# A change to a kernel

A Trainium2 kernel in raw Bass. Each change is traced through the code before it is run; then its result is given, and at the end why.

## The inputs

From the reference program:

~~~python
kernel_name = 'mk_decoder_postln_d2_seqx_r4_d4b7d4'
~~~

The reference program's inputs, by name, type and shape:

~~~text
x: float32 [2, 1024, 256]
ctx_1024: float32 [2, 154, 256]
L0_attn_Wqkv: float32 [768, 256]
L0_attn_Wout: float32 [256, 256]
L0_ffn_W_r: float32 [256, 256]
L0_ffn_W_k: float32 [256, 256]
L0_ffn_W_v: float32 [256, 256]
L0_ffn_mu_r: float32 [256]
L0_ffn_mu_k: float32 [256]
L1_attn_gate_W: float32 [2304, 256]
L1_attn_value_W: float32 [256, 256]
L1_attn_gamma: float32 [256]
L1_attn_beta: float32 [256]
L1_ffn_input_patterns: float32 [2048, 256]
L1_ffn_process_input_weights: float32 [1024, 2048]
L1_ffn_process_values: float32 [1024, 128]
L1_ffn_output_input_weights: float32 [2048, 128]
L1_ffn_output_patterns: float32 [2048, 256]
~~~

## The kernel

This version passes the check below. Parts that the changes do not touch are left out, as marked.

~~~python
from contextlib import ExitStack
import concourse.bass as bass
# ... lines 3 to 8 stand in the diff
P = 128
SHIFTS = (0, -32, -16, -4, -1, 1, 4, 16, 32)
HALO = 32
BIG = 1e30
EPS = 1e-5
def decoder(nc, x, ctx_in, w_qkv, w_out, w_r, w_k, w_v, mu_r, mu_k, gate_w, value_w, gamma, beta,
            in_pat, proc_w, proc_v, out_w, out_pat, out, wave_d, wave_r, upto=99):
    B, L, D = x.shape
    TOK = B * L
    NT = TOK // P
    NG = 4
    G = TOK // NG
    TB = L // P
# ... lines 22 to 31 left out
    NIN, NPROC, NOUT, DPV = in_pat.shape[0], proc_w.shape[0], out_w.shape[0], proc_v.shape[1]
    KIN, KPROC, KOUT = max(NIN // 8, 64), max(NPROC // 8, 32), max(NOUT // 8, 64)
    with ExitStack() as top:
        block_stack = ExitStack()
        def sb(stack, name, shape, dt=F32):
            return stack.enter_context(nc.sbuf_tensor(name, shape, dt))
        def sem(name):
            return top.enter_context(nc.semaphore(name))
        X = sb(top, "X", [P, NT, D])
        XT = [sb(top, f"XT{i}", [P, 2, TOK]) for i in range(2)]
        ident = sb(top, "ident", [P, P])
        ones = sb(top, "ones", [P, P])
        nhalf = sb(top, "nhalf", [P, 4])
        bigt = sb(top, "bigt", [P, C * B * T * W // P // 8])
        res = sb(top, "res", [P, 2, 4, D])
# ... lines 47 to 50 left out
        ctxA = [sb(top, f"ctxA{b}", [P, D]) for b in range(B)]
        ctxB = [sb(top, f"ctxB{b}", [P, D]) for b in range(B)]
        ctxBB = sb(top, "ctxBB", [P, D])
# ... lines 54 to 59 left out
        wsT = sb(a_mem, "wsT", [P, 5, 2, D])
# ... lines 61 to 78 left out
        oT = sb(at_mem, "oT", [P, 2, TOK])
# ... lines 80 to 118 left out
        w_mem.close()
        p_mem = ExitStack()
        tmpa = sb(p_mem, "tmpa", [P, L])
# ... lines 122 to 156 stand in the diff
        M = [PS[:, 2 + i, :] for i in range(6)]
        ld_wq, ld_ws, ld_wg, ld_ctx, ld_vec = (sem(n) for n in ("ld_wq", "ld_ws", "ld_wg", "ld_ctx", "ld_vec"))
        ld_x = [sem(f"ld_x{g}") for g in range(NG)]
        consts = sem("consts")
        tp_done, tp_out = sem("tp_done"), sem("tp_out")
        dv = sem("dv")
        q_mm, q_sb, k_mm, k_sb, v_mm, v_sb = (sem(n) for n in ("q_mm", "q_sb", "k_mm", "k_sb", "v_mm", "v_sb"))
        s_mm, s_sub, w_exp, nd_mm, o_sb = (sem(n) for n in ("s_mm", "s_sub", "w_exp", "nd_mm", "o_sb"))
        par_ok = sem("par_ok")
        NL = range(1, 7)
        pm = [None] + [sem(f"pm{n}") for n in NL]
        rs = [None] + [sem(f"rs{n}") for n in NL]
        vr = [None] + [sem(f"vr{n}") for n in NL]
        sd = [None] + [sem(f"sd{n}") for n in NL]
        xo = [None] + [sem(f"xo{n}") for n in NL]
# ... lines 172 to 174 left out
        vv_mm, vv_sb, halo, g_mm, g_sig, g_mul, acc_sb, at_mm, at_rd = (
            sem(n) for n in ("vv_mm", "vv_sb", "halo", "g_mm", "g_sig", "g_mul", "acc_sb", "at_mm", "at_rd"))
        wt_half, k_free, c_zero, big_ok = sem("wt_half"), sem("k_free"), sem("c_zero"), sem("big_ok")
        a_ok, sq_sb, c2_sb, d_mm, d_max, d_rt, dw_fill, big_st, dw_st, dw_ld = (
            sem(n) for n in ("a_ok", "sq_sb", "c2_sb", "d_mm", "d_max", "d_rt", "dw_fill", "big_st", "dw_st", "dw_ld"))
        w_init, w_min, w_row, w_edge = (sem(n) for n in ("w_init", "w_min", "w_row", "w_edge"))
        rw_st = [sem(f"rw_st{i}") for i in range(-(-T // 16))]
        rrA_ld, rrB_ld, pad_ok, z_ok, io_f, z_mm, p_ok = (
            sem(n) for n in ("rrA_ld", "rrB_ld", "pad_ok", "z_ok", "io_f", "z_mm", "p_ok"))
        chased = [sem(f"chased{b}") for b in range(B)]
# ... lines 185 to 194 stand in the diff
        TP_E = TP_X1 + NT
        TP_X2 = TP_E + NT
# ... lines 197 to 206 stand in the diff
            n = min(T, t0 + STEP) - t0
            STORES[t0] = 2 * B if (t0 + 1) % RING + n > RING else B
        def stored(eng, t):
            eng.wait_ge(rw_st[t // STEP], 16 * STORES[t // STEP * STEP])
        block = block_stack.enter_context(nc.Block())
        def rows(w):
            return w.rearrange("(r p) c -> p r c", p=P)
        @block.sync
        def _(sp):
# ... lines 216 to 248 left out
            for b in range(B):
# ... lines 250 to 252 left out
                sp.dma_start(skewed(wave_d, b, P, SB_), chunks(Drow[32 * b:32 * b + SB_, 2, :])).then_inc(dw_st, 16)
            sp.wait_ge(dw_st, 64)
            sp.wait_ge(dw_fill, 1)
# ... lines 256 to 261 stand in the diff
                sp.wait_ge(w_row, t1)
                for b in range(B):
                    s0 = (t0 + 1) % RING
# ... lines 265 to 270 left out
                if t0 < tA <= t1:
# ... lines 272 to 274 left out
                    for b in range(B):
                        sp.dma_start(chunks(Rc[:, b, 1:L + 1]), skewed(wave_r, b, 0, P)).then_inc(rrA_ld, 16)
                        sp.dma_start(chunks(Rp[1:P, b, 1:L + 1]), skewed(wave_r, b, 0, P - 1)).then_inc(rrA_ld, 16)
            for s0 in range(0, T, STEP):
                sp.wait_ge(rw_st[s0 // STEP], 16 * STORES[s0])
            for b in range(B):
                q0 = 32 * b
                sp.dma_start(chunks(Rc[q0:q0 + SB_, 2, 1:L + 1]), skewed(wave_r, b, P, SB_)).then_inc(rrB_ld, 16)
                sp.dma_start(chunks(Rp[q0:q0 + SB_, 2, 1:L + 1]), skewed(wave_r, b, P - 1, SB_)).then_inc(rrB_ld, 16)
            if upto <= 5:
                sp.wait_ge(xo[5], NT)
# ... lines 286 to 294 stand in the diff
                if n >= 3:
                    sp.wait_ge(pw_used, n - 2)
                sp.dma_start(pwt[:, n % 3, :], rows(proc_w)[:, n % NP_, :]).then_inc(ld_pw[n % 3], 16)
            for g in range(NG):
                sp.wait_ge(xo[6], 4 * g + 4)
                sp.dma_start(ot[:, 4 * g:4 * g + 4, :], X[:, 4 * g:4 * g + 4, :]).then_inc(out_st, 16)
            sp.wait_ge(out_st, 16 * NG)
# ... lines 302 to 313 left out
        def _(pool):
# ... lines 315 to 352 left out
            nc.gpsimd.iota(Zi[0:1, 0:2, :], pattern=[[1, 2 * L]], base=0, channel_multiplier=0).then_inc(io_f, 1)
            nc.gpsimd.memset(zrow[:, :, S:S + 1], float(2 * (L - 1))).then_inc(io_f, 1)
# ... lines 355 to 359 left out
            for g in range(NG):
                inv_std(vr[5], sd[5], g)
# ... lines 362 to 373 stand in the diff
        @block.scalar
        def _(act):
            def pair(i):
                return TP[i % 2][:, 0:2 * P].rearrange("p (k c) -> p k c", k=2)
            def tp_copy(i, dst, n=P):
                act.wait_ge(tp_done, i + 1)
                nc.scalar.copy(dst, pair(i)[:, :, 0:n]).then_inc(tp_out, 1)
            def x_copy(first, buf, t):
                tp_copy(first + t, XT[buf][:, :, P * t:P * t + P])
# ... lines 383 to 403 left out
            for t in range(NT + 2):
                if t < NT:
# ... lines 406 to 408 left out
                    nc.scalar.activation(Et[:, t % 4, :], M[4 + t % 2][:, 0:S], ACT.Exp, scale=float(D) ** -0.5,
                                         bias=nmx[:, t:t + 1], accum_out=ssum[:, t:t + 1]).then_inc(l_exp, 1)
# ... lines 411 to 434 left out
            for u in range(8):
                c, g = u // NG, u % NG
                act.wait_ge(vv_mm, u + 1)
                c0 = HALO + (g % 2) * G
# ... lines 439 to 446 left out
            for t in range(NT):
                x_copy(TP_X4, 0, t)
                if t % 4 == 3:
                    g = t // 4
                    act.wait_ge(tp_out, TP_X4 + t + 1)
                    for k in range(2):
                        nc.scalar.activation(XT[1][:, k, G * g:G * g + G], XT[0][:, k, G * g:G * g + G], ACT.Square).then_inc(sq_sb, 1)
            for u in range(2 * NG):
                g, r = u // 2, u % 2
                b, h = g // 2, g % 2
                act.wait_ge(d_max, u + 1)
# ... lines 458 to 498 stand in the diff
                if i >= 2:
                    pe.wait_ge(tp_out, i - 1)
                nc.tensor.transpose(TP[i % 2][0:lo.shape[1], 0:n], lo, ident[0:n, 0:n])
                nc.tensor.transpose(TP[i % 2][0:hi.shape[1], P:P + n], hi, ident[0:n, 0:n]).then_inc(tp_done, 1)
            def turn_tile(i, src, n=P):
                turn(i, src[:, 0:P], src[:, P:2 * P], n)
            def accumulate(dst, parts, sem_=None):
                for i, (a, b_) in enumerate(parts):
                    last = nc.tensor.matmul(dst, a, b_, start=i == 0, stop=i == len(parts) - 1)
                if sem_ is not None:
                    last.then_inc(sem_, 1)
# ... lines 510 to 549 left out
            for q in range(9):
# ... lines 551 to 558 left out
                if q >= 1:
# ... lines 560 to 562 left out
                    for j in range(4):
# ... lines 564 to 568 left out
                        last = nc.tensor.matmul(M[5][r, :], halves[:, :, :].rearrange("p h d -> p (h d)"),
                                                Wx[:, u % 8, :], start=True, stop=True)
                    last.then_inc(nd_mm, 1)
                    side_jobs(q - 1)
            for t in range(NT):
                pe.wait_ge(o_sb, 2 * (t // 4) + 2)
# ... lines 575 to 581 stand in the diff
                for t in range(NT):
                    pe.wait_ge(xo[n], t + 1)
                    turn_tile(first + t, X[:, t, :])
            turn_x(TP_X1, 1)
            for t in range(NT + 3):
                if t < NT:
                    pe.wait_ge(tp_out, TP_X1 + t + 1)
# ... lines 589 to 640 left out
            def turn_mixed(g):
                pe.wait_ge(acc_sb, 2 * g + 2)
                pe.wait_ge(at_rd, 4 * g) if g else None
                for j in range(4):
                    for c in range(2):
                        c0 = 256 * (j % 2) + P * c
                        last = nc.tensor.transpose(M[4 + j // 2][:, c0:c0 + P], acc[:, g % 2, c, P * j:P * j + P], ident[:, :])
# ... lines 648 to 663 left out
            pe.wait_ge(tp_out, TP_X4 + NT)
            for u in range(2 * NG):
# ... lines 666 to 668 left out
                if u >= 4:
                    pe.wait_ge(d_max, u - 3)
                q0, n = (0, P) if r == 0 else (32 * b, SB_)
                cols = slice(0, P) if r == 0 else slice(P, S)
# ... lines 673 to 678 stand in the diff
                for n, (i0, cnt_) in enumerate(((0, P), (P, SB_))):
                    q0 = 0 if n == 0 else 32 * b
                    for e in range(2):
                        last = nc.tensor.matmul(M[b][q0:q0 + cnt_, 2 * n + e:2 * n + e + 1], zrow[:, b, i0 + e:i0 + e + cnt_],
                                                ones[0:1, 0:1], start=True, stop=True)
                last.then_inc(z_mm, 1)
            for t in range(NT):
                b, c0 = t // TB, P * (t % TB)
                pe.wait_ge(p_ok, 2 * b + 2)
# ... lines 688 to 744 stand in the diff
            def tick(ins):
                ins.then_inc(dv, 1)
                steps[0] += 1
            def settle(but=0):
                dve.wait_ge(dv, steps[0] - but)
# ... lines 750 to 758 left out
            def norm(n, g, summed):
                if g >= 2:
                    dve.wait_ge(xo[n], 4 * g - 4)
                elif g == 0 and n >= 2:
                    dve.wait_ge(xo[n - 1], NT)
                for j in range(4):
                    summed(4 * g + j, res[:, g % 2, j, :]).then_inc(rs[n], 1)
                dve.wait_ge(rs[n], 4 * g + 4)
                moments(lambda j: res[:, g % 2, j, :], vr[n], g)
            def apply(n, g):
                dve.wait_ge(sd[n], g + 1)
                for j in range(4):
                    t = 4 * g + j
                    V.tensor_scalar(X[:, t, :], res[:, g % 2, j, :], mv[:, t, 0:1], rstd[:, t:t + 1],
                                    ALU.subtract, ALU.mult).then_inc(xo[n], 1)
            def plus_x(n):
                def summed(t, dst):
                    dve.wait_ge(pm[n], t + 1)
                    return V.tensor_tensor(dst, M[t % 4][:, 0:D], X[:, t, :], ALU.add)
                return summed
# ... lines 779 to 821 left out
            for g in range(NG):
                norm(1, g, plus_x(1))
                if g:
                    apply(1, g - 1)
            apply(1, NG - 1)
            if upto < 2:
                return
            for t in range(NT):
                dve.wait_ge(l_mm, t + 1)
                tick(V.tensor_reduce(mx[:, t:t + 1], M[4 + t % 2][:, 0:S], AX.X, ALU.max))
# ... lines 832 to 838 stand in the diff
                        tick(V.reciprocal(rsum[:, s:s + 1], ssum[:, s:s + 1]))
                        settle()
                        return V.scalar_tensor_tensor(out=dst, in0=M[s % 4][:, 0:D], scalar=rsum[:, s:s + 1], in1=X[:, s, :], op0=ALU.mult, op1=ALU.add)
                    norm(2, g, summed)
                    if g:
                        apply(2, g - 1)
# ... lines 845 to 853 left out
            for n in range(2):
                for b in range(B):
                    dve.wait_ge(tp_out, TP_X2 + TB * b + TB)
                    c0 = L * b
# ... lines 858 to 862 left out
                    for k in range(2):
                        dst = (mixT if n == 0 else XT[0])[:, k, c0:c0 + L]
# ... lines 865 to 908 left out
            for g in range(NG):
                b, h = g // 2, g % 2
                for c in range(2):
                    for n in range(NSH):
# ... lines 913 to 915 left out
                        dst = acc[:, g % 2, c, :] if n == 0 else pr[:, u % 4, :]
# ... lines 917 to 923 left out
                    V.tensor_tensor(acc[:, g % 2, c, :], acc[:, g % 2, c, :], pr[:, u % 4, :], ALU.add).then_inc(acc_sb, 1)
                    if c == 0 and g >= 1:
                        mixed_norm(g - 1)
            mixed_norm(NG - 1)
            if upto < 5:
                return
# ... lines 930 to 936 stand in the diff
                settle()
            tick(V.scalar_tensor_tensor(out=adump[:, :], in0=ctxBB[:, :], scalar=1.0, in1=ctxBB[:, :], op0=ALU.mult, op1=ALU.mult,
                                        accum_out=aa[:, 2:3]))
            settle()
            V.memset(Mw[:, :, :], 0.0).then_inc(c2_sb, 2)
            for u in range(2 * NG):
# ... lines 943 to 972 left out
            for n, k in enumerate((2, 0, 1)):
# ... lines 974 to 979 left out
                settle()
                tick(V.tensor_tensor(tmpa[:, :], tmpa[:, :], tmpb[:, :], ALU.mult))
                settle()
                if n:
                    dve.wait_ge(z_ok, n)
# ... lines 985 to 990 stand in the diff
                tick(V.tensor_copy(zcol[32 * b:32 * b + SB_, 2 + b, :], M[b][32 * b:32 * b + SB_, 2:4]))
                settle()
                for k in (b, 2 + b):
                    if b or k > 1:
                        dve.wait_ge(p_ok, 2 * b + (1 if k > 1 else 0))
                    tick(V.tensor_scalar(tmpa[:, :], iota2[:, :], zcol[:, k, 0:1], None, ALU.is_ge))
                    settle()
# ... lines 998 to 1083 stand in the diff
        "L1_ffn_process_input_weights", "L1_ffn_process_values", "L1_ffn_output_input_weights", "L1_ffn_output_patterns"]
def build(nc, arrays_of, upto=99):
    args = [nc.dram_tensor(f"in_{n}", a.shape, F32, kind="ExternalInput").ap() for n, a in arrays_of.items()]
    out = nc.dram_tensor("out_0", arrays_of["x"].shape, F32, kind="ExternalOutput").ap()
# ... lines 1088 to 1100 left out
~~~

## The check

Each version is built for the chip and then run in the instruction-level simulator with its race detector on. The run must end, and the outputs must be finite and agree with the reference within bounds. A version can fail by a data race, a semaphore race, a deadlock, NaN or inf, wrong values, a read of memory that it has not written, or a refusal by the build. The simulator fills memory that was never written with NaN and refuses most reads of bytes that still belong to an earlier tile. The race detector takes semaphore waits and drains, with what follows from them, as order. Queue order serves between TensorE's matmuls and transposes, except in the row-tile case below; on another engine it does not order a compute instruction's write after an earlier compute instruction's read, whatever the distance. It also counts as data races, when nothing orders them, two engines on one PSUM bank and 32-partition quadrant, reads included; two matmuls from different row tiles of one tiling mode into one bank and quadrant; and two Pool instructions in which different Q7 cores both read or both write the same 16 partitions, the cores being counted from each operand's start partition. A wait on an engine's compute instruction covers its earlier compute instructions. Most reads of SBUF or PSUM bytes last written under another tensor's name are refused, padding included.

## Change 1, to the kernel above

~~~diff
--- before.py
+++ after.py
@@ -3,6 +3,7 @@
 from concourse import mybir
 F32 = mybir.dt.float32
 I32 = mybir.dt.int32
+BF16 = mybir.dt.bfloat16
 ALU = mybir.AluOpType
 ACT = mybir.ActivationFunctionType
 AX = mybir.AxisListType
@@ -122,35 +123,38 @@
         tmpb = sb(p_mem, "tmpb", [P, L])
         Zf = sb(p_mem, "Zf", [P, L])
         Pm = sb(p_mem, "Pm", [P, 4, L])
+        owT = sb(p_mem, "owT", [P, NOUT])
+        pv = sb(p_mem, "pv", [P, NPROC // P, DPV])
+        op = sb(p_mem, "op", [P, NOUT // P, D])
+        pwt = sb(p_mem, "pwt", [P, 3, NIN])
         p_mem.close()
         b_mem.close()
+        ipraw = XT[1][:, :, :].rearrange("p k t -> p (k t)").rearrange("p (r c) -> p r c", c=D)
+        ipT = XT[0]
+        owraw = res[:, :, :, :].rearrange("p a j c -> p (a j c)").rearrange("p (r c) -> p r c", c=DPV)
         c_mem = ExitStack()
-        ipraw = sb(c_mem, "ipraw", [P, NIN // P, D])
-        ipT = sb(c_mem, "ipT", [P, 2, NIN])
-        owraw = sb(c_mem, "owraw", [P, NOUT // P, DPV])
-        owT = sb(c_mem, "owT", [P, NOUT])
-        pv = sb(c_mem, "pv", [P, NPROC // P, DPV])
-        op = sb(c_mem, "op", [P, NOUT // P, D])
-        acts = sb(c_mem, "acts", [P, B, 16])
-        lt = sb(c_mem, "lt", [P, P])
-        gt = sb(c_mem, "gt", [P, P])
-        row = sb(c_mem, "row", [P, NIN])
-        dg = sb(c_mem, "dg", [P, 2, 4, P])
-        ddump = sb(c_mem, "ddump", [P, 2, 2, P])
-        mact = sb(c_mem, "mact", [P, 16])
+        acts = sb(c_mem, "acts", [P, B, 16, 2])
+        mact = sb(c_mem, "mact", [P, B, 16])
+        before = sb(c_mem, "before", [P, P])
+        after = sb(c_mem, "after", [P, P])
+        ones_h = sb(c_mem, "ones_h", [P, P], BF16)
+        row = sb(c_mem, "row", [P, B, NIN])
+        row2 = sb(c_mem, "row2", [P, NPROC])
+        krow = sb(c_mem, "krow", [P, NIN])
+        CR = 4
+        less = sb(c_mem, "less", [P, CR, NIN], BF16)
+        tied = sb(c_mem, "tied", [P, CR, P], BF16)
+        cdump = sb(c_mem, "cdump", [P, 2, NIN], BF16)
+        cnt = sb(c_mem, "cnt", [P, 3, NPROC // P])
+        msk = sb(c_mem, "msk", [P, NPROC // P])
         wt = sb(c_mem, "wt", [P, 8])
-        cdump = sb(c_mem, "cdump", [P, 2, NIN])
-        cnt = sb(c_mem, "cnt", [P, 4, 16])
-        rank = sb(c_mem, "rank", [P, 2, 16])
-        msk = sb(c_mem, "msk", [P, 16])
+        pacc = sb(c_mem, "pacc", [P, 8])
+        pact = sb(c_mem, "pact", [P, 8])
+        pex = sb(c_mem, "pex", [P, 8])
+        sc = sb(c_mem, "sc", [P, 4])
+        agg = sb(c_mem, "agg", [P, 1])
+        oact = sb(c_mem, "oact", [P, B, 16])
         kept = sb(c_mem, "kept", [P, 16])
-        pwt = sb(c_mem, "pwt", [P, 3, NIN])
-        pacc = sb(c_mem, "pacc", [P, 8])
-        pact = sb(c_mem, "pact", [P, 16])
-        pex = sb(c_mem, "pex", [P, 8])
-        sc = sb(c_mem, "sc", [P, 8])
-        agg = sb(c_mem, "agg", [P, 1])
-        oact = sb(c_mem, "oact", [P, 16])
         c_mem.close()
         PS = top.enter_context(nc.psum_tensor("PS", [P, 8, 512], F32))
         TP = [PS[:, i, :] for i in range(2)]
@@ -185,10 +189,11 @@
         ld_ip, ld_ow, ld_pv, ld_op = sem("ld_ip"), sem("ld_ow"), sem("ld_pv"), sem("ld_op")
         ld_pw = [sem(f"ld_pw{i}") for i in range(3)]
         pw_used = sem("pw_used")
-        a_mm, a_gelu, dg_ok, bc_mm, bc_out, p_pre, p_act, c_ok = (
-            sem(n) for n in ("a_mm", "a_gelu", "dg_ok", "bc_mm", "bc_out", "p_pre", "p_act", "c_ok"))
-        e_arg, e_ok, wt_ok, tot_mm, agg_ok, oa_mm, oa_act, ko_ok, f_mm = (
-            sem(n) for n in ("e_arg", "e_ok", "wt_ok", "tot_mm", "agg_ok", "oa_mm", "oa_act", "ko_ok", "f_mm"))
+        ow_t, ow_sb, a_mm, a_gelu, m_ok, bc_mm, bc_out, row2_free, kept_ok = (
+            sem(n) for n in ("ow_t", "ow_sb", "a_mm", "a_gelu", "m_ok", "bc_mm", "bc_out", "row2_free", "kept_ok"))
+        cmp_ok, rank_mm, p_pre, p_act, c_ok, e_arg, e_ok, wt_ok, tot_mm, agg_ok, oa_mm, oa_act, kc_mm, ko_ok, f_mm = (
+            sem(n) for n in ("cmp_ok", "rank_mm", "p_pre", "p_act", "c_ok", "e_arg", "e_ok", "wt_ok", "tot_mm", "agg_ok",
+                             "oa_mm", "oa_act", "kc_mm", "ko_ok", "f_mm"))
         out_st = sem("out_st")
         TP_WQ, TP_X0, TP_CTX, TP_WS, TP_WG = 0, 6, 22, 26, 36
         TP_X1 = TP_WG + 2 * NSH
@@ -197,10 +202,30 @@
         TP_X3 = TP_X2 + NT
         TP_X4 = TP_X3 + NT
         TP_IP = TP_X4 + NT
-        TP_OW = TP_IP + NIN // P
-        TP_X5 = TP_OW + NOUT // P // 2
+        TP_X5 = TP_IP + NIN // P
         SIDE = [range(0, 4), range(4, 9), range(9, 14), range(14, 19), range(19, 24), range(24, 28), range(28, 32), range(0)]
         NP_ = NPROC // P
+        NQ = NIN // P
+        assert NOUT == NIN
+        def items(g):
+            return [("new", 4 * g + j) for j in range(4)] + [("old", h) for h in range(g)]
+        ITEMS = [(g, it) for g in range(4) for it in items(g)]
+        OPS = [4 if kind == "old" else 2 if q % 4 == 3 else 3 for _, (kind, q) in ITEMS]
+        ROWS = ([("in", 0, g) for g in range(4)] + [("in", 1, g) for g in range(3)] + [("proc", 0, g) for g in range(2)]
+                + [("in", 1, 3)] + [("out", 0, g) for g in range(4)] + [("proc", 1, g) for g in range(2)]
+                + [("out", 1, g) for g in range(4)])
+        BEHIND = {u: [] for u in range(B * NQ)}
+        BEHIND[0] += [("turn", t) for t in range(TB, TB + 4)]
+        BEHIND[2] += [("turn", t) for t in range(TB + 4, NT)]
+        for n, (b, g) in enumerate((b, g) for b in range(B) for g in range(4)):
+            if 4 * n + 5 < B * NQ:
+                BEHIND[4 * n + 5].append(("row", ("in", b, g)))
+                todo = [("rank", b, i) for i, (g_, _) in enumerate(ITEMS) if g_ == g]
+                for k in range(4):
+                    part = todo[2 * k:2 * k + 2]
+                    BEHIND.setdefault(4 * n + 6 + k, [])
+                    BEHIND[4 * n + 6 + k] += part
+        PROC_AT = 29
         STEP = 16
         STORES = {}
         for t0 in range(0, T, STEP):
@@ -256,6 +281,10 @@
             for b in range(B):
                 sp.dma_start(Dw[32 * b + 1:32 * b + 1 + C, :, :].rearrange("p t w -> p (t w)"),
                              wave_d[b * C:(b + 1) * C].rearrange("p t w -> p (t w)")).then_inc(dw_ld, 16)
+            sp.wait_ge(d_mm, 2 * NG)
+            sp.dma_start(ipraw, rows(in_pat)).then_inc(ld_ip, 16)
+            sp.wait_ge(xo[4], NT)
+            sp.dma_start(owraw, rows(out_w)).then_inc(ld_ow, 16)
             tA = P + SKEW * (C - 1)
             for t0 in list(range(0, T, STEP)):
                 t1 = min(T, t0 + STEP)
@@ -286,9 +315,6 @@
                 sp.dma_start(ot, X[:, :, :]).then_inc(out_st, 16)
                 sp.wait_ge(out_st, 16)
                 return
-            sp.wait_ge(pm[5], NT)
-            sp.dma_start(ipraw[:, :, :], rows(in_pat)).then_inc(ld_ip, 16)
-            sp.dma_start(owraw[:, :, :], rows(out_w)).then_inc(ld_ow, 16)
             sp.dma_start(pv[:, :, :], rows(proc_v)).then_inc(ld_pv, 16)
             sp.dma_start(op[:, :, :], rows(out_pat)).then_inc(ld_op, 16)
             for n in range(B * NP_):
@@ -362,12 +388,13 @@
             if upto < 6:
                 return
             pool.wait_ge(pm[5], NT)
-            nc.gpsimd.memset(lt[:, :], 1.0).then_inc(c_ok, 1)
-            nc.gpsimd.memset(gt[:, :], 1.0).then_inc(c_ok, 1)
-            pool.wait_ge(c_ok, 2)
-            nc.gpsimd.affine_select(out=lt[:, :], in_=lt[:, :], compare_op=ALU.is_gt, fill=0.0, base=0,
+            nc.gpsimd.memset(before[:, :], 1.0).then_inc(c_ok, 1)
+            nc.gpsimd.memset(after[:, :], 1.0).then_inc(c_ok, 1)
+            nc.gpsimd.memset(ones_h[:, :], 1.0).then_inc(c_ok, 1)
+            pool.wait_ge(c_ok, 3)
+            nc.gpsimd.affine_select(out=before[:, :], in_=before[:, :], compare_op=ALU.is_gt, fill=0.0, base=0,
                                     pattern=[[-1, P]], channel_multiplier=1).then_inc(c_ok, 1)
-            nc.gpsimd.affine_select(out=gt[:, :], in_=gt[:, :], compare_op=ALU.is_gt, fill=0.0, base=0,
+            nc.gpsimd.affine_select(out=after[:, :], in_=after[:, :], compare_op=ALU.is_gt, fill=0.0, base=0,
                                     pattern=[[1, P]], channel_multiplier=-1).then_inc(c_ok, 1)
             for g in range(NG):
                 inv_std(vr[6], sd[6], g)
@@ -458,41 +485,61 @@
                 q0, n = (0, P) if r == 0 else (32 * b, SB_)
                 dst = Drow[q0:q0 + n, b if r == 0 else 2, G * h:G * h + G]
                 nc.scalar.activation(dst, dst, ACT.Sqrt).then_inc(d_rt, 1)
+            for r in range(NIN // P):
+                tp_copy(TP_IP + r, ipT[:, :, P * r:P * r + P])
             act.wait_ge(io_f, 5)
             walk_back(act, nc.scalar.copy, 0)
             if upto < 6:
                 return
-            for r in range(NIN // P):
-                tp_copy(TP_IP + r, ipT[:, :, P * r:P * r + P])
-            for r in range(NOUT // P // 2):
-                tp_copy(TP_OW + r, owT[:, 2 * P * r:2 * P * r + 2 * P].rearrange("p (k c) -> p k c", k=2))
-            for t in range(NT):
+            for t in range(TB):
                 x_copy(TP_X5, 1, t)
-            for u in range(B * 16):
-                act.wait_ge(a_mm, u + 1)
-                both = PS[:, 2 + 2 * (u % 2):4 + 2 * (u % 2), :]
-                nc.scalar.activation(both, both, ACT.Gelu,
-                                     accum_out=acts[:, u // 16, u % 16:u % 16 + 1]).then_inc(a_gelu, 1)
-            def spread_copy(base, n):
-                for i in range(n):
-                    act.wait_ge(bc_mm, base + i + 1)
-                    nc.scalar.copy(row[:, 512 * i:512 * i + 512], M[(base + i) % 2]).then_inc(bc_out, 1)
-            for b in range(B):
-                o = 14 * b
-                act.wait_ge(k_free, 4 * b) if b else None
-                spread_copy(o, 4)
-                act.wait_ge(k_free, 4 * b + 1)
-                spread_copy(o + 4, 4)
+            def row_copy(what):
+                s = ROWS.index(what)
+                kind, b, g = what
+                act.wait_ge(bc_mm, s + 1)
+                if kind == "out":
+                    act.wait_ge(kept_ok, b + 1)
+                if kind == "proc" and b:
+                    act.wait_ge(row2_free, b)
+                dst = row2[:, 512 * g:512 * g + 512] if kind == "proc" else row[:, b, 512 * g:512 * g + 512]
+                nc.scalar.copy(dst, TP[0]).then_inc(bc_out, 1)
+            def proc_gelu(b):
                 act.wait_ge(p_pre, b + 1)
-                nc.scalar.activation(pact[:, 0:NP_], pacc[:, :], ACT.Gelu).then_inc(p_act, 1)
-                act.wait_ge(k_free, 4 * b + 2)
-                spread_copy(o + 8, 2)
+                nc.scalar.activation(pact[:, :], pacc[:, :], ACT.Gelu).then_inc(p_act, 1)
+            def behind(job):
+                if job[0] == "turn":
+                    x_copy(TP_X5, 1, job[1])
+                elif job[0] == "row":
+                    row_copy(job[1])
+            def proc_exp(b):
                 act.wait_ge(e_arg, b + 1)
-                nc.scalar.activation(pex[:, :], pact[:, 0:NP_], ACT.Exp, bias=sc[:, 1:2]).then_inc(e_ok, 1)
+                nc.scalar.activation(pex[:, :], pact[:, :], ACT.Exp, bias=sc[:, 1:2]).then_inc(e_ok, 1)
+            def out_gelu(b):
                 act.wait_ge(oa_mm, b + 1)
-                nc.scalar.activation(oact[:, :], M[2][:, 0:16], ACT.Gelu).then_inc(oa_act, 1)
-                act.wait_ge(k_free, 4 * b + 3)
-                spread_copy(o + 10, 4)
+                nc.scalar.activation(oact[:, b, :], TP[1][:, 16:16 + NQ], ACT.Gelu).then_inc(oa_act, 1)
+            for u in range(B * NQ):
+                b, q = u // NQ, u % NQ
+                for h in range(2):
+                    act.wait_ge(a_mm, 2 * u + h + 1)
+                    nc.scalar.activation(M[h], M[h], ACT.Gelu, accum_out=acts[:, b, q, h:h + 1]).then_inc(a_gelu, 1)
+                for job in BEHIND[u]:
+                    behind(job)
+                if u == PROC_AT:
+                    proc_gelu(0)
+                    for g in range(2):
+                        row_copy(("proc", 0, g))
+            row_copy(("in", 1, 3))
+            proc_exp(0)
+            out_gelu(0)
+            for g in range(4):
+                row_copy(("out", 0, g))
+            proc_gelu(1)
+            for g in range(2):
+                row_copy(("proc", 1, g))
+            proc_exp(1)
+            out_gelu(1)
+            for g in range(4):
+                row_copy(("out", 1, g))
         @block.tensor
         def _(pe):
             def turn(i, lo, hi, n=P):
@@ -575,7 +622,7 @@
                 pe.wait_ge(s_sub, 32)
                 if t >= 4:
                     pe.wait_ge(rs[1], t - 3)
-                accumulate(M[t % 4][:, 0:D], [(XT[0][:, k, P * t:P * t + P] if False else oT[:, k, P * t:P * t + P], wsT[:, 0, k, :]) for k in range(2)], pm[1])
+                accumulate(M[t % 4][:, 0:D], [(oT[:, k, P * t:P * t + P], wsT[:, 0, k, :]) for k in range(2)], pm[1])
             if upto < 2:
                 return
             def turn_x(first, n):
@@ -673,6 +720,15 @@
                 accumulate(M[u % 4][q0:q0 + n, :],
                            [(ctx2[b][:, k, cols], XT[0][:, k, G * g:G * g + G]) for k in range(2)]
                            + [(ones[:, 0:n], XT[1][:, k, G * g:G * g + G]) for k in range(2)], d_mm)
+            pe.wait_ge(ld_ip, 16)
+            for r in range(NIN // P):
+                turn_tile(TP_IP + r, ipraw[:, r, :])
+            pe.wait_ge(ld_ow, 16)
+            pe.wait_ge(d_max, 2 * NG)
+            for k in range(4):
+                for j in range(4):
+                    last = nc.tensor.transpose(M[2 + k][:, P * j:P * j + P], owraw[:, 4 * k + j, :], ident[:, :])
+                last.then_inc(ow_t, 1)
             for b in range(B):
                 pe.wait_ge(chased[b], S)
                 pe.wait_ge(io_f, 3)
@@ -688,57 +744,126 @@
                 if t >= 4:
                     pe.wait_ge(rs[5], t - 3)
                 else:
-                    pe.wait_ge(p_ok, 4)
-                accumulate(M[t % 4][:, 0:D], [(Pm[:, b, c0:c0 + P], ctxA[b][:, :]), (Pm[:, 2 + b, c0:c0 + P], ctxBB[:, :])], pm[5])
+                    pe.wait_ge(ow_sb, 4)
+                accumulate(M[2 + t % 4][:, 0:D], [(Pm[:, b, c0:c0 + P], ctxA[b][:, :]), (Pm[:, 2 + b, c0:c0 + P], ctxBB[:, :])], pm[5])
             if upto < 6:
                 return
-            pe.wait_ge(ld_ip, 16)
-            for r in range(NIN // P):
-                turn_tile(TP_IP + r, ipraw[:, r, :])
-            pe.wait_ge(ld_ow, 16)
-            for r in range(NOUT // P // 2):
-                turn(TP_OW + r, owraw[:, 2 * r, :], owraw[:, 2 * r + 1, :])
-            turn_x(TP_X5, 5)
-            pe.wait_ge(tp_out, TP_X5 + NT)
-            for u in range(B * 16):
-                b, q = u // 16, u % 16
-                if u >= 2:
-                    pe.wait_ge(a_gelu, u - 1)
-                for h in range(2):
-                    accumulate(M[2 * (u % 2) + h], [(ipT[:, k, P * q:P * q + P], XT[1][:, k, L * b + G * h:L * b + G * h + G]) for k in range(2)],
-                               a_mm if h else None)
-            pe.wait_ge(a_gelu, B * 16)
-            def spread(base, n):
-                for i in range(n):
-                    pe.wait_ge(dg_ok, 4 * (base + i + 1))
-                    if base + i >= 2:
-                        pe.wait_ge(bc_out, base + i - 1)
+            def turn_x5(t):
+                pe.wait_ge(xo[5], t + 1)
+                turn_tile(TP_X5 + t, X[:, t, :])
+            for t in range(TB):
+                turn_x5(t)
+            def make_row(what):
+                s = ROWS.index(what)
+                kind, b, g = what
+                if kind == "in":
+                    pe.wait_ge(m_ok, 4 * b + g + 1)
+                    vals = mact[:, b, :]
+                elif kind == "proc":
+                    pe.wait_ge(p_act, b + 1)
+                    vals = pact[:, :]
+                else:
+                    pe.wait_ge(oa_act, b + 1)
+                    vals = oact[:, b, :]
+                if s:
+                    pe.wait_ge(bc_out, s)
+                else:
+                    pe.wait_ge(tp_out, TP_X5 + NT)
+                for j in range(4):
+                    v = vals[:, 4 * g + j:4 * g + j + 1]
+                    last = nc.tensor.transpose(TP[0][:, P * j:P * j + P],
+                                               bass.AP(tensor=v.tensor, offset=v.offset, ap=[v.ap[0], [0, P]]), ident[:, :])
+                last.then_inc(bc_mm, 1)
+            def rank(c, i):
+                g, (kind, q) = ITEMS[i]
+                n = len(ITEMS) * c + i
+                pe.wait_ge(cmp_ok, sum(OPS) * c + sum(OPS[:i + 1]))
+                if i == 0:
+                    if c:
+                        pe.wait_ge(kept_ok, c)
+                    else:
+                        pe.wait_ge(rs[5], NT)
+                        pe.wait_ge(c_ok, 5)
+                if kind == "new":
+                    for k in range(g + 1):
+                        nc.tensor.matmul(M[2 + k], ones_h[:, :], less[:, n % CR, 512 * k:512 * k + 512],
+                                         start=q == 4 * k, stop=q == NQ - 1 and k < g)
+                    last = nc.tensor.matmul(M[2 + g][:, P * (q % 4):P * (q % 4) + P], ones_h[:, :], tied[:, n % CR, :],
+                                            start=False, stop=False)
+                else:
                     for j in range(4):
-                        last = nc.tensor.matmul(M[(base + i) % 2][:, P * j:P * j + P], ones[:, :], dg[:, (base + i) % 2, j, :], start=True, stop=True)
-                    last.then_inc(bc_mm, 1)
-            pe.wait_ge(ld_pv, 16)
-            pe.wait_ge(ld_op, 16)
-            for b in range(B):
-                o = 14 * b
-                spread(o, 4)
-                spread(o + 4, 4)
-                spread(o + 8, 2)
+                        last = nc.tensor.matmul(M[2 + g], ones_h[:, :], less[:, n % CR, 512 * j:512 * j + 512],
+                                                start=False, stop=j == 3 and i == len(ITEMS) - 1)
+                last.then_inc(rank_mm, 1)
+            def behind(job):
+                if job[0] == "turn":
+                    turn_x5(job[1])
+                elif job[0] == "row":
+                    make_row(job[1])
+                else:
+                    rank(job[1], job[2])
+            def aggregate(b):
                 pe.wait_ge(wt_ok, b + 1)
-                nc.tensor.matmul(M[3][:, 0:NP_], ones[:, :], wt[:, :], start=True, stop=True)
+                if b:
+                    pe.wait_ge(ko_ok, b)
+                nc.tensor.matmul(TP[1][:, 0:NP_], ones[:, :], wt[:, :], start=True, stop=True)
                 for r in range(NP_):
-                    last = nc.tensor.matmul(M[4][:, 0:1], pv[:, r, :], wt[:, r:r + 1], start=r == 0, stop=r == NP_ - 1)
+                    last = nc.tensor.matmul(TP[1][:, 8:9], pv[:, r, :], wt[:, r:r + 1], start=r == 0, stop=r == NP_ - 1)
                 last.then_inc(tot_mm, 1)
                 pe.wait_ge(agg_ok, b + 1)
-                for q in range(16):
-                    last = nc.tensor.matmul(M[2][:, q:q + 1], owT[:, P * q:P * q + P], agg[:, :], start=True, stop=True)
+                for q in range(NQ):
+                    last = nc.tensor.matmul(TP[1][:, 16 + q:17 + q], owT[:, P * q:P * q + P], agg[:, :], start=True, stop=True)
                 last.then_inc(oa_mm, 1)
-                spread(o + 10, 4)
+            def rank_group(c, g):
+                for i, (g_, _) in enumerate(ITEMS):
+                    if g_ == g:
+                        rank(c, i)
+            def output(b):
+                pe.wait_ge(kept_ok, 2 + b + 1)
+                for q in range(NQ):
+                    last = nc.tensor.transpose(TP[1][:, 32 + q:33 + q], krow[0:1, P * q:P * q + P], ident[0:1, 0:1])
+                last.then_inc(kc_mm, 1)
                 pe.wait_ge(ko_ok, b + 1)
-                for q in range(16):
+                for q in range(NQ):
                     a = kept[:, q:q + 1]
-                    last = nc.tensor.matmul(M[5][:, 256 * b:256 * b + 256], bass.AP(tensor=a.tensor, offset=a.offset, ap=[a.ap[0], [0, P]]),
-                                            op[:, q, :], start=q == 0, stop=q == 15)
+                    last = nc.tensor.matmul(M[b][:, 0:D], bass.AP(tensor=a.tensor, offset=a.offset, ap=[a.ap[0], [0, P]]),
+                                            op[:, q, :], start=q == 0, stop=q == NQ - 1)
                 last.then_inc(f_mm, 1)
+            for u in range(B * NQ):
+                b, q = u // NQ, u % NQ
+                if q == 0:
+                    pe.wait_ge(tp_out, TP_X5 + TB * b + TB)
+                for h in range(2):
+                    if u:
+                        pe.wait_ge(a_gelu, 2 * u + h - 1)
+                    accumulate(M[h], [(ipT[:, k, P * q:P * q + P], XT[1][:, k, L * b + G * h:L * b + G * h + G]) for k in range(2)], a_mm)
+                for job in BEHIND[u]:
+                    behind(job)
+                if u == PROC_AT:
+                    for g in range(2):
+                        make_row(("proc", 0, g))
+            for u in range(B * NQ, max(BEHIND) + 1):
+                for job in BEHIND[u]:
+                    behind(job)
+            pe.wait_ge(a_gelu, 2 * B * NQ)
+            make_row(("in", 1, 3))
+            rank_group(1, 3)
+            pe.wait_ge(ld_pv, 16)
+            aggregate(0)
+            for g in range(4):
+                make_row(("out", 0, g))
+            for g in range(4):
+                rank_group(2, g)
+            for g in range(2):
+                make_row(("proc", 1, g))
+            pe.wait_ge(ld_op, 16)
+            output(0)
+            aggregate(1)
+            for g in range(4):
+                make_row(("out", 1, g))
+            for g in range(4):
+                rank_group(3, g)
+            output(1)
         @block.vector
         def _(dve):
             steps = [0]
@@ -832,7 +957,6 @@
                 settle()
                 V.tensor_scalar(nmx[:, t:t + 1], mx[:, t:t + 1], -float(D) ** -0.5, None, ALU.mult).then_inc(l_mx, 1)
                 if t % 4 == 3 and t >= 7:
-                    softened(t // 4 - 1, dve, V, tick, settle, norm, apply) if False else None
                     g = t // 4 - 1
                     def summed(s, dst):
                         dve.wait_ge(pm[2], s + 1)
@@ -930,7 +1054,6 @@
             for b in range(B):
                 tick(V.tensor_scalar(ctx2[b][:, :, :], ctxT[b][:, :, :], -2.0, None, ALU.mult))
                 settle()
-                V.engine_nop().then_inc(c2_sb, 1) if False else None
             for b in range(B):
                 tick(V.scalar_tensor_tensor(out=adump[:, :], in0=ctxA[b][:, :], scalar=1.0, in1=ctxA[b][:, :], op0=ALU.mult, op1=ALU.mult,
                                             accum_out=aa[:, b:b + 1]))
@@ -985,6 +1108,12 @@
                 tick(V.tensor_tensor_scan(Zf[:, :], tmpa[:, :], tmpa[:, :], 0.0, ALU.max, ALU.max))
                 settle()
                 V.tensor_copy(Zi[:, k, :], Zf[:, :]).then_inc(z_ok, 1)
+            def warped(t, dst):
+                dve.wait_ge(pm[5], t + 1)
+                return V.tensor_tensor(dst, M[2 + t % 4][:, 0:D], X[:, t, :], ALU.add)
+            for k in range(4):
+                dve.wait_ge(ow_t, k + 1)
+                V.tensor_copy(owT[:, 512 * k:512 * k + 512], M[2 + k]).then_inc(ow_sb, 1)
             for b in range(B):
                 dve.wait_ge(z_mm, b + 1)
                 tick(V.tensor_copy(zcol[:, b, :], M[b][:, 0:2]))
@@ -998,86 +1127,129 @@
                     V.scalar_tensor_tensor(out=Pm[:, k, :], in0=iota2[:, :], scalar=zcol[:, k, 1:2], in1=tmpa[:, :],
                                            op0=ALU.is_le, op1=ALU.mult).then_inc(p_ok, 1)
             for g in range(NG):
-                norm(5, g, plus_x(5))
+                norm(5, g, warped)
                 if g:
                     apply(5, g - 1)
             apply(5, NG - 1)
             if upto < 6:
                 return
-            dve.wait_ge(c_ok, 4)
-            dve.wait_ge(a_gelu, B * 16)
-            def spread_diag(base, vals, n):
-                for i in range(n):
-                    if base + i >= 2:
-                        dve.wait_ge(bc_mm, base + i - 1)
-                    for j in range(4):
-                        V.tensor_scalar(dg[:, (base + i) % 2, j, :], ident[:, :], vals[:, 4 * i + j:4 * i + j + 1], None, ALU.mult).then_inc(dg_ok, 1)
-            def choose(vals, Q, K, base):
-                spread_diag(base, vals, Q // 4)
-                tick(V.memset(cnt[:, :, :], 0.0))
-                settle()
-                dve.wait_ge(bc_out, base + Q // 4)
-                for q in range(Q):
-                    v, c0, c1 = vals[:, q:q + 1], P * q, P * q + P
-                    settle(4 if q else 0)
-                    if q:
-                        tick(V.tensor_scalar(cdump[:, q % 2, 0:c0], row[:, 0:c0], v, 0.0, ALU.is_ge, ALU.add, accum_out=cnt[:, 0, q:q + 1]))
-                    if q < Q - 1:
-                        tick(V.tensor_scalar(cdump[:, q % 2, c1:P * Q], row[:, c1:P * Q], v, 0.0, ALU.is_gt, ALU.add, accum_out=cnt[:, 1, q:q + 1]))
-                    tick(V.scalar_tensor_tensor(out=ddump[:, q % 2, 0, :], in0=row[:, c0:c1], scalar=v, in1=lt[:, :], op0=ALU.is_ge, op1=ALU.mult, accum_out=cnt[:, 2, q:q + 1]))
-                    tick(V.scalar_tensor_tensor(out=ddump[:, q % 2, 1, :], in0=row[:, c0:c1], scalar=v, in1=gt[:, :], op0=ALU.is_gt, op1=ALU.mult, accum_out=cnt[:, 3, q:q + 1]))
-                settle()
-                tick(V.tensor_tensor(rank[:, 0, 0:Q], cnt[:, 0, 0:Q], cnt[:, 1, 0:Q], ALU.add))
-                tick(V.tensor_tensor(rank[:, 1, 0:Q], cnt[:, 2, 0:Q], cnt[:, 3, 0:Q], ALU.add))
-                settle()
-                tick(V.tensor_tensor(rank[:, 0, 0:Q], rank[:, 0, 0:Q], rank[:, 1, 0:Q], ALU.add))
-                settle()
-                tick(V.tensor_scalar(msk[:, 0:Q], rank[:, 0, 0:Q], float(K), None, ALU.is_lt))
-                settle()
-            for b in range(B):
-                o = 14 * b
-                tick(V.tensor_scalar(mact[:, :], acts[:, b, :], 1.0 / L, None, ALU.mult))
-                settle()
-                choose(mact, 16, KIN, o)
-                tick(V.tensor_tensor(kept[:, :], mact[:, :], msk[:, :], ALU.mult))
-                settle()
-                V.memset(sc[:, 7:8], 0.0).then_inc(k_free, 1)
-                spread_diag(o + 4, kept, 4)
-                dve.wait_ge(bc_out, o + 8)
-                for r in range(NP_):
+            dve.wait_ge(c_ok, 5)
+            made = [0]
+            def compare(vals, r, g):
+                for kind, q in items(g):
+                    slot = made[0] % CR
+                    if made[0] >= CR:
+                        dve.wait_ge(rank_mm, made[0] - CR + 1)
+                    if kind == "new":
+                        v, c0, c1, c2 = vals[:, q:q + 1], P * q, P * q + P, 512 * (g + 1)
+                        V.tensor_scalar(less[:, slot, 0:c1], r[:, 0:c1], v, None, ALU.is_lt).then_inc(cmp_ok, 1)
+                        if c1 < c2:
+                            V.tensor_scalar(less[:, slot, c1:c2], r[:, c1:c2], v, None, ALU.is_le).then_inc(cmp_ok, 1)
+                        V.scalar_tensor_tensor(out=tied[:, slot, :], in0=r[:, c0:c1], scalar=v, in1=after[:, :],
+                                               op0=ALU.is_equal, op1=ALU.mult).then_inc(cmp_ok, 1)
+                    else:
+                        for j in range(4):
+                            V.tensor_scalar(less[:, slot, 512 * j:512 * j + 512], r[:, 512 * g:512 * g + 512],
+                                            vals[:, 4 * q + j:4 * q + j + 1], None, ALU.is_le).then_inc(cmp_ok, 1)
+                    made[0] += 1
+            def row_ready(what):
+                dve.wait_ge(bc_out, ROWS.index(what) + 1)
+            def inputs(b, g):
+                mean(b, g)
+                row_ready(("in", b, g))
+                compare(mact[:, b, :], row[:, b, :], g)
+            def mean(b, g):
+                dve.wait_ge(a_gelu, 2 * (NQ * b + 4 * g + 4))
+                m = mact[:, b, 4 * g:4 * g + 4]
+                tick(V.tensor_tensor(m, acts[:, b, 4 * g:4 * g + 4, 0], acts[:, b, 4 * g:4 * g + 4, 1], ALU.add))
+                settle()
+                V.tensor_scalar(m, m, 1.0 / L, None, ALU.mult).then_inc(m_ok, 1)
+                dve.wait_ge(m_ok, 4 * b + g + 1)
+            def keep(c, b, n, K):
+                dve.wait_ge(rank_mm, len(ITEMS) * (c + 1))
+                V.scalar_tensor_tensor(out=krow[0:n, :], in0=PS[0:n, 4:8, :].rearrange("p a b -> p (a b)"), scalar=float(K),
+                                       in1=row[0:n, b, :], op0=ALU.is_lt, op1=ALU.mult).then_inc(kept_ok, 1)
+                dve.wait_ge(kept_ok, c + 1)
+            def process(b, parts):
+                for r in parts:
                     n = NP_ * b + r
                     dve.wait_ge(ld_pw[n % 3], 16 * (n // 3 + 1))
                     if n >= 2:
                         dve.wait_ge(pw_used, n - 1)
-                    V.scalar_tensor_tensor(out=cdump[:, r % 2, :], in0=pwt[:, n % 3, :], scalar=1.0, in1=row[:, :], op0=ALU.mult, op1=ALU.mult,
+                    if r == 0 and b:
+                        dve.wait_ge(p_act, b)
+                    V.scalar_tensor_tensor(out=cdump[:, r % 2, :], in0=pwt[:, n % 3, :], scalar=1.0, in1=krow[:, :], op0=ALU.mult, op1=ALU.mult,
                                            accum_out=pacc[:, r:r + 1]).then_inc(pw_used, 1)
-                dve.wait_ge(pw_used, NP_ * (b + 1))
-                V.memset(sc[:, 7:8], 0.0).then_inc(p_pre, 1)
-                V.memset(sc[:, 6:7], 0.0).then_inc(k_free, 1)
+                    if r == NP_ - 1:
+                        dve.wait_ge(pw_used, n + 1)
+                        V.memset(sc[:, 3:4], 0.0).then_inc(p_pre, 1)
+            def weigh(b):
                 dve.wait_ge(p_act, b + 1)
-                choose(pact, NP_, KPROC, o + 8)
-                tick(V.tensor_reduce(sc[:, 0:1], row[:, 0:NPROC], AX.X, ALU.max))
-                settle()
+                tick(V.memset(cnt[:, :, :], 0.0))
+                settle()
+                row_ready(("proc", b, 1))
+                for q in range(NP_):
+                    v, c0, c1 = pact[:, q:q + 1], P * q, P * q + P
+                    settle(3 if q else 0)
+                    if q:
+                        tick(V.tensor_scalar(cdump[:, q % 2, 0:c0], row2[:, 0:c0], v, 0.0, ALU.is_ge, ALU.add, accum_out=cnt[:, 0, q:q + 1]))
+                    tick(V.tensor_scalar(cdump[:, q % 2, c0:NPROC], row2[:, c0:NPROC], v, 0.0, ALU.is_gt, ALU.add, accum_out=cnt[:, 1, q:q + 1]))
+                    tick(V.scalar_tensor_tensor(out=cdump[:, q % 2, NPROC:NPROC + P], in0=row2[:, c0:c1], scalar=v, in1=before[:, :],
+                                                op0=ALU.is_equal, op1=ALU.mult, accum_out=cnt[:, 2, q:q + 1]))
+                V.tensor_reduce(sc[:, 0:1], row2[:, :], AX.X, ALU.max).then_inc(row2_free, 1)
+                dve.wait_ge(row2_free, b + 1)
                 V.tensor_scalar(sc[:, 1:2], sc[:, 0:1], -1.0, None, ALU.mult).then_inc(e_arg, 1)
+                settle()
+                tick(V.tensor_tensor(cnt[:, 0, :], cnt[:, 0, :], cnt[:, 1, :], ALU.add))
+                settle()
+                tick(V.tensor_tensor(cnt[:, 0, :], cnt[:, 0, :], cnt[:, 2, :], ALU.add))
+                settle()
+                tick(V.tensor_scalar(msk[:, :], cnt[:, 0, :], float(KPROC), None, ALU.is_lt))
+                settle()
                 dve.wait_ge(e_ok, b + 1)
-                V.tensor_tensor(wt[:, :], pex[:, :], msk[:, 0:NP_], ALU.mult).then_inc(wt_ok, 1)
+                V.tensor_tensor(wt[:, :], pex[:, :], msk[:, :], ALU.mult).then_inc(wt_ok, 1)
+            def aggregate(b):
                 dve.wait_ge(tot_mm, b + 1)
-                tick(V.tensor_reduce(sc[:, 2:3], M[3][:, 0:NP_], AX.X, ALU.add))
-                settle()
-                tick(V.reciprocal(sc[:, 3:4], sc[:, 2:3]))
-                settle()
-                V.tensor_scalar(agg[:, :], M[4][:, 0:1], sc[:, 3:4], None, ALU.mult).then_inc(agg_ok, 1)
-                V.memset(sc[:, 5:6], 0.0).then_inc(k_free, 1)
-                dve.wait_ge(oa_act, b + 1)
-                choose(oact, 16, KOUT, o + 10)
-                V.tensor_tensor(kept[:, :], oact[:, :], msk[:, :], ALU.mult).then_inc(ko_ok, 1)
-                V.memset(sc[:, 4:5], 0.0).then_inc(k_free, 1)
+                tick(V.tensor_reduce(sc[:, 2:3], TP[1][:, 0:NP_], AX.X, ALU.add))
+                settle()
+                tick(V.reciprocal(sc[:, 2:3], sc[:, 2:3]))
+                settle()
+                V.tensor_scalar(agg[:, :], TP[1][:, 8:9], sc[:, 2:3], None, ALU.mult).then_inc(agg_ok, 1)
+            def outputs(b):
+                for g in range(4):
+                    row_ready(("out", b, g))
+                    compare(oact[:, b, :], row[:, b, :], g)
+                keep(2 + b, b, 1, KOUT)
+                dve.wait_ge(kc_mm, b + 1)
+                V.tensor_copy(kept[:, :], TP[1][:, 32:32 + NQ]).then_inc(ko_ok, 1)
+            def last_norm(b):
                 dve.wait_ge(f_mm, b + 1)
-                def patterned(t, dst):
-                    return V.tensor_tensor(dst, M[5][:, 256 * b:256 * b + 256], X[:, t, :], ALU.add)
                 for g in (2 * b, 2 * b + 1):
-                    norm(6, g, patterned)
-                    apply(6, g)
+                    norm(6, g, lambda t, dst: V.tensor_tensor(dst, M[b][:, 0:D], X[:, t, :], ALU.add))
+                    if g % 2:
+                        apply(6, g - 1)
+                apply(6, 2 * b + 1)
+            for g in range(4):
+                inputs(0, g)
+            keep(0, 0, P, KIN)
+            process(0, range(0, 4))
+            inputs(1, 0)
+            process(0, range(4, NP_))
+            inputs(1, 1)
+            inputs(1, 2)
+            weigh(0)
+            inputs(1, 3)
+            aggregate(0)
+            dve.wait_ge(pw_used, NP_)
+            keep(1, 1, P, KIN)
+            process(1, range(NP_))
+            dve.wait_ge(pw_used, 2 * NP_)
+            outputs(0)
+            weigh(1)
+            aggregate(1)
+            last_norm(0)
+            outputs(1)
+            last_norm(1)
         block_stack.close()
 _INS = ["x", "ctx_1024", "L0_attn_Wqkv", "L0_attn_Wout", "L0_ffn_W_r", "L0_ffn_W_k", "L0_ffn_W_v", "L0_ffn_mu_r",
         "L0_ffn_mu_k", "L1_attn_gate_W", "L1_attn_value_W", "L1_attn_gamma", "L1_attn_beta", "L1_ffn_input_patterns",
~~~

### Trace

1. The diff, hunk by hunk.
- Header: adds `BF16`.
- Memory: `owT`, `pv`, `op`, `pwt` move to `p_mem`; `ipraw` becomes a view of `XT[1]`, `ipT` is `XT[0]`, `owraw` a view of `res`; new `c_mem` buffers (`row`, `row2`, `krow`, bf16 `less`, `tied`, `cdump`).
- Semaphores: `ow_t`, `ow_sb`, `m_ok`, `row2_free`, `kept_ok`, `cmp_ok`, `rank_mm`, `kc_mm` come in; `dg_ok` goes and `k_free` loses its last-phase uses.
- Schedule tables: `ITEMS`, `OPS`, `ROWS`, `BEHIND`, `PROC_AT = 29`.
- Sync: `ipraw` load after `d_mm`, `owraw` load after `xo[4]`.
- Pool: masks `before`, `after`, `ones_h`, with `c_ok` reaching 5.
- Scalar: `ipT` copies earlier; half-bank Gelu; `row_copy`; a new tail.
- Tensor: `owraw` transposes to banks 4-7, `pm[5]` in `M[2 + t % 4]`, Gelu matmuls in `M[0]`, `M[1]`, ranks by matmul in banks 4-7.
- Vector: `owT` copies, `warped`, `compare`, `keep`, `process`, `weigh`, `outputs`, and their order.
- Dead expressions (`if False`) are dropped.

2. Sizes. The uses give L=1024, TOK=2048, G=512, NT=16, D=256, NIN=NOUT=2048, NPROC=1024, so NQ=16, NP_=8. `XT[1]` has 4096 floats per partition, which equals 16 x 256 for `ipraw`; `res` has 2048, which equals 16 x 128 for `owraw`. The views fit. The full space sum, and whether `c_mem` reaches `owT`, depend on left-out lines 80 to 118 and cannot be formed.

3. Does the `ipraw` load overwrite squares still being read? Sync waits `d_mm` for 2*NG = 8, the last reader of `XT[1]`. `ipT` copies on Scalar wait `tp_done` for transposes that PE issues after those matmuls. The Trainium skill says matmuls complete in program order, so the `XT[0]` reads are over. `owraw` into `res` waits `xo[4]` at 16, and `norm(5)` reuses `res` only after Vector's `dve.wait_ge(ow_t, k + 1)` up to 4. This closes.

4. Banks 4-7. The `owraw` transposes wait `d_max` 8; Vector copies them out, `ow_sb` reaches 4, and `pm[5]` tiles 0-3 wait for it. Later tiles wait `rs[5]` at t-3. Rank c=0, item 0, waits `rs[5]` 16; rank c at item 0 otherwise waits `kept_ok` c. `keep` waits `rank_mm` for all items. No engine pair is left unordered on these banks.

5. Is the rank itself right? Group g holds 4 new and g old items, 22 in all. For q=4g+j, columns 0:c1 use `is_lt`, later ones `is_le`, and `tied` counts equality with column > partition through `after`. Lower indices win ties. Bank k starts at q=4k, where k=g for the first time. `OPS` gives 3, 3, 3, 2 for new items and 4 for old ones, matching `compare`: `c1 < c2` fails only for j=3. The counts agree.

6. Gelu loop. At u=0 PE writes `M[0]`, `M[1]`. At u=1, h=0 it waits `a_gelu` 1, at h=1 it waits 2; at u=31, h=1 it waits 62. Each names the preceding user of the same bank. Turns sit behind u=0 and u=2; the first row at u=5 waits `tp_out` at `TP_X5 + NT`, so bank 0 is free of turns.

7. `BEHIND` rows fall at 4n+5: 5, 9, 13, 17, 21, 25, 29. For n=7 the value 33 fails `< 32`, so row ("in",1,3) is made in the tails. `ROWS` has indices 0-6 for those seven, 7 and 8 for ("proc",0,0/1), and 9 for ("in",1,3). The order matches PE: seven rows, two proc rows at u=29, then `make_row(("in", 1, 3))`.

8. Can u=29 block? PE waits `p_act` 1; Scalar's `proc_gelu(0)` waits `p_pre` 1. Vector reaches that in `process(0, range(4, NP_))`, before `inputs(1, 1)`, and after `inputs(1, 0)`, whose row came at u=21 and whose ranks run at 22 onward. Then `inputs(1, 1)` needs the row of u=25, and `inputs(1, 2)` the row of u=29 and ranks at u=30 to 33. Scalar copies the two proc rows at 29 and goes on with Gelu 30 and 31. All of this advances.

9. What does each engine want next? Vector's order is
`inputs(1, 2)`, `weigh(0)`, `inputs(1, 3)`.
Inside `weigh(0)`, `row_ready(("proc", b, 1))` wants `bc_out` 9, which Scalar gave at u=29. Vector counts, raises `row2_free` to 1 and `e_arg` to 1, then meets `dve.wait_ge(e_ok, b + 1)`, that is `e_ok` 1.

10. Who raises `e_ok`? Only `proc_exp`, on Scalar. Scalar's tail begins
`row_copy(("in", 1, 3))`, then `proc_exp(0)`.
The copy has s=9 and executes `act.wait_ge(bc_mm, s + 1)`, that is `bc_mm` 10. Only `make_row` raises `bc_mm`; nine rows have been made so far.

11. Can PE make the tenth row? `make_row(("in", 1, 3))` does `pe.wait_ge(m_ok, 4 * b + g + 1)` with b=1, g=3: `m_ok` 8. Only `mean` raises `m_ok`, once per (b, g). Vector has run (0,0) to (0,3) and (1,0) to (1,2), giving 7. The eighth is `mean(1, 3)` inside `inputs(1, 3)`, behind `weigh(0)` in Vector's own stream.

12. The cycle: Vector in `weigh(0)` waits `e_ok` 1; Scalar waits `bc_mm` 10 before it can run the Exp; PE waits `m_ok` 8; that comes only from Vector past `weigh(0)`. Does some engine have another path to these lines? Each stream executes its waits in program order, and no other increment of `e_ok`, `bc_mm` or `m_ok` is printed. PE cannot skip `make_row` either. The cycle stands for every timing.

13. Remaining places, briefly. `row` for "out" waits `kept_ok` b+1; `row2` reuse waits `row2_free`; `krow` overwrite waits `pw_used` 8 and later `kc_mm`; `pacc` reuse waits `p_act`. These are ordered. The bf16 `cdump` outputs keep their sums in fp32 `pacc` and `cnt`, so no sum is narrowed. `keep` reads one PSUM input and one SBUF input, which the Trainium skill permits for VectorE.

14. Weighing. No earlier race or illegal operand appears in the printed lines; the memory overlap is an unseen risk only. The certain fault is the three-engine wait cycle in the last phase: `weigh(0)` stands before `inputs(1, 3)` on Vector, while Scalar copies row ("in",1,3) before `proc_exp(0)`. The forecast is that the run never ends.

Verdict before the run: it deadlocks (chance of passing: 3 in 100).

### Result

The version deadlocked.

~~~text
DeadlockException: Deadlock detected!
simulate(): machine quiescent with 17 timeline(s) still parked — deadlock:
  core 0 I-10103: parked on SemWait { wait: SyncWait { sync_type: semaphore, id: 226, ant_name: Some("m_ok"), wait_mode: sem_ge_imm, wait_value: Some(8), wait_reg: None }, receive_overhead_ns: 12 }
  core 0 I-13601: parked on SemWait { wait: SyncWait { sync_type: semaphore, id: 237, ant_name: Some("e_ok"), wait_mode: sem_ge_imm, wait_value: Some(1), wait_reg: None }, receive_overhead_ns: 7 }
  core 0 I-186: parked on SemWait { wait: SyncWait { sync_type: semaphore, id: 221, ant_name: Some("pw_used"), wait_mode: sem_ge_imm, wait_value: Some(9), wait_reg: None }, receive_overhead_ns: 0 }
  core 0 I-3677: parked on SemWait { wait: SyncWait { sync_type: semaphore, id: 142, ant_name: Some("vr6"), wait_mode: sem_ge_imm, wait_value: Some(1), wait_reg: None }, receive_overhead_ns: 35 }
[cut]
~~~

## Trying a fix

Step 12 already names this cycle. The message confirms two of its waits: `m_ok` 8 is PE's and `e_ok` 1 is Vector's. Scalar's is in the cut part; `pw_used` 9 and `vr6` 1 follow. Scalar has to run `proc_exp(0)` before `row_copy(("in", 1, 3))`.

~~~diff
--- before.py
+++ after.py
@@ -529,6 +529,6 @@
                     for g in range(2):
                         row_copy(("proc", 0, g))
+            proc_exp(0)
             row_copy(("in", 1, 3))
-            proc_exp(0)
             out_gelu(0)
             for g in range(4):
~~~

`proc_exp(0)` needs `e_arg` 1, which `weigh(0)` raises once `bc_out` is 9. Vector then reaches `mean(1, 3)`, so `m_ok` 8, `bc_mm` 10 and `bc_out` 10 follow in turn. `ROWS` order stays. The tail for batch 1 already has matching orders on all three engines, and its reuse of `pact`, `pex` and `sc` is ordered by waits. The risk left is memory: `c_mem` and the moved `p_mem` tensors rest on left-out lines. Chance of passing: 77 in 100.

The patched version passed the check.

The run confirms that the wait cycle is gone and that no second fault showed, the layouts resting on left-out lines included; the patched version was not run on a chip. The swap cures the fault with no added wait. It constrains nothing further: Vector's order puts the Exp for batch 0 before `mean(1, 3)` anyway. Calling `weigh(0)` after `inputs(1, 3)` on Vector is another place to mend, untested.

## Why change 1 failed

The rule is that of in-order streams: an engine passes its waits in program order, so an increment that stands behind a wait cannot help to release it. Before the change, the input Gelus of both batches ran first. One loop over `b` on each of PE, Scalar and Vector then held the later stages, rows included, and finished them for batch 0 before those of batch 1, so no batch 1 row could stand ahead of the Exp for batch 0. A chip would hang too, since the code's waits cannot be met whatever the timing (not run).

The trace in hindsight. Steps 9 to 12 decided it: they name the three waits with the right values. Step 1 has two slips that bear on nothing. It lists `row` and `cdump` among the new `c_mem` buffers; both names stood there before and were resized or retyped. It also says "half-bank Gelu", but each Gelu now covers one whole bank, `M[h]`, where the old one covered two banks. Step 8 puts ranks at u=30 to 33; the six items of group 2 fill only u=30 to 32 and the list at 33 is empty, which does not alter its argument. The other counts hold on recount: 22 items, nine rows made, seven `m_ok`. Step 2 left the space total open because lines are left out; the build went through to a simulation, which settles that it fits. The patched version keeps the layouts and ordering judged in steps 3 to 7 and 13, and its pass supports them.

To carry over. When a change interleaves work for two batches over several in-order engines, list each engine's order of the shared stages and follow every wait to its producer. A helper that contains a wait on another engine can close a cycle when that engine must first do a stage that the helper's caller feeds only later.
